# Ten-deep loading of the final sums through the x1 buffer, with four output buffers and a revised tail schedule

A Trainium2 kernel in raw Bass, reviewed for correctness before it was run.

## The reference

~~~python
import numpy as np
import jax
import jax.numpy as jnp
def _softmax(x, axis=-1):
    return jax.nn.softmax(x, axis=axis)
def _gelu(x):
    return jax.nn.gelu(x, approximate=True)
def _silu(x):
    return jax.nn.silu(x)
def _sigmoid(x):
    return jax.nn.sigmoid(x)
def _layernorm(x, axis=-1, eps=1e-05):
    m = jnp.mean(x, axis=axis, keepdims=True)
    v = jnp.var(x, axis=axis, keepdims=True)
    return (x - m) / jnp.sqrt(v + eps)
def _scatter_add(tgt, idx, src, axis=0):
    return tgt.at[idx].add(src)
def _segment_sum(src, seg, n):
    return jax.ops.segment_sum(src, seg, n)
kernel_name = 'mk_seq_postln_d1_jaxref_r8_0fd8a5'
def setup_inputs(seed: int=0):
    np.random.seed(seed)
    _w = jnp.asarray
    def _L0_attn_setup():
        import jax, jax.numpy as jnp
        import numpy as np
        D_MODEL = 128
        D_STATE = 16
        LN_EPS = 1e-05
        def _layernorm(x, w, b):
            mu = jnp.mean(x, axis=-1, keepdims=True)
            var = jnp.mean(jnp.square(x - mu), axis=-1, keepdims=True)
            return (x - mu) * jax.lax.rsqrt(var + LN_EPS) * w + b
        key = jax.random.key(seed)
        ks = jax.random.split(key, 12)
        B, S, D, N = (8, 512, D_MODEL, D_STATE)
        sD = 1.0 / np.sqrt(D)
        sN = 1.0 / np.sqrt(N)
        return {'x': jax.random.normal(ks[0], (B, S, D), dtype=jnp.float32), 'Ws': jax.random.uniform(ks[1], (N, D), jnp.float32, -sD, sD), 'bs': jax.random.uniform(ks[2], (N,), jnp.float32, -sD, sD), 'Wi': jax.random.uniform(ks[3], (N, D), jnp.float32, -sD, sD), 'bi': jax.random.uniform(ks[4], (N,), jnp.float32, -sD, sD), 'Wo': jax.random.uniform(ks[5], (D, N), jnp.float32, -sN, sN), 'bo': jax.random.uniform(ks[6], (D,), jnp.float32, -sN, sN), 'Wg': jax.random.uniform(ks[7], (D, D), jnp.float32, -sD, sD), 'bg': jax.random.uniform(ks[8], (D,), jnp.float32, -sD, sD), 'ln_w': jnp.ones((D,), jnp.float32), 'ln_b': jnp.zeros((D,), jnp.float32), 'A': jax.random.normal(ks[9], (N, N), dtype=jnp.float32) * 0.01}
    _L0_attn_in = _L0_attn_setup()
    def _L0_ffn_setup():
        import jax, jax.numpy as jnp
        import numpy as np
        from jax import lax
        D = 128
        H = 176
        E = 8
        K = 2
        ROUTER_SCALE = 1.0
        def _expert(x, w1, b1, w3, b3, w2, b2):
            h = jax.nn.silu((x @ w1 + b1) * (x @ w3 + b3))
            return h @ w2 + b2
        key = jax.random.key(seed)
        ks = jax.random.split(key, 16)
        s = 0.02
        inp = {'x': jax.random.normal(ks[0], (2, 256, D), dtype=jnp.float32), 'gate_w': jax.random.normal(ks[1], (E, D), dtype=jnp.float32) * s, 'gate_b': jax.random.normal(ks[2], (E,), dtype=jnp.float32) * s, 'w1': jax.random.normal(ks[3], (E, D, H), dtype=jnp.float32) * s, 'b1': jax.random.normal(ks[4], (E, H), dtype=jnp.float32) * s, 'w3': jax.random.normal(ks[5], (E, D, H), dtype=jnp.float32) * s, 'b3': jax.random.normal(ks[6], (E, H), dtype=jnp.float32) * s, 'w2': jax.random.normal(ks[7], (E, H, D), dtype=jnp.float32) * s, 'b2': jax.random.normal(ks[8], (E, D), dtype=jnp.float32) * s, 'sw1': jax.random.normal(ks[9], (D, H), dtype=jnp.float32) * s, 'sb1': jax.random.normal(ks[10], (H,), dtype=jnp.float32) * s, 'sw3': jax.random.normal(ks[11], (D, H), dtype=jnp.float32) * s, 'sb3': jax.random.normal(ks[12], (H,), dtype=jnp.float32) * s, 'sw2': jax.random.normal(ks[13], (H, D), dtype=jnp.float32) * s, 'sb2': jax.random.normal(ks[14], (D,), dtype=jnp.float32) * s}
        return inp
    _L0_ffn_in = _L0_ffn_setup()
    _d = {'L0_attn_x': _L0_attn_in['x'], 'L0_attn_Ws': _L0_attn_in['Ws'], 'L0_attn_bs': _L0_attn_in['bs'], 'L0_attn_Wi': _L0_attn_in['Wi'], 'L0_attn_bi': _L0_attn_in['bi'], 'L0_attn_Wo': _L0_attn_in['Wo'], 'L0_attn_bo': _L0_attn_in['bo'], 'L0_attn_Wg': _L0_attn_in['Wg'], 'L0_attn_bg': _L0_attn_in['bg'], 'L0_attn_ln_w': _L0_attn_in['ln_w'], 'L0_attn_ln_b': _L0_attn_in['ln_b'], 'L0_attn_A': _L0_attn_in['A'], 'L0_ffn_gate_w': _L0_ffn_in['gate_w'], 'L0_ffn_gate_b': _L0_ffn_in['gate_b'], 'L0_ffn_w1': _L0_ffn_in['w1'], 'L0_ffn_b1': _L0_ffn_in['b1'], 'L0_ffn_w3': _L0_ffn_in['w3'], 'L0_ffn_b3': _L0_ffn_in['b3'], 'L0_ffn_w2': _L0_ffn_in['w2'], 'L0_ffn_b2': _L0_ffn_in['b2'], 'L0_ffn_sw1': _L0_ffn_in['sw1'], 'L0_ffn_sb1': _L0_ffn_in['sb1'], 'L0_ffn_sw3': _L0_ffn_in['sw3'], 'L0_ffn_sb3': _L0_ffn_in['sb3'], 'L0_ffn_sw2': _L0_ffn_in['sw2'], 'L0_ffn_sb2': _L0_ffn_in['sb2']}
    _x0 = _d['L0_attn_x']
    _d['L0_attn_x'] = jax.random.normal(jax.random.fold_in(jax.random.key(seed), 1), (32, 256, 128), dtype=_x0.dtype)
    del _x0
    return _d
def reference(L0_attn_x, L0_attn_Ws, L0_attn_bs, L0_attn_Wi, L0_attn_bi, L0_attn_Wo, L0_attn_bo, L0_attn_Wg, L0_attn_bg, L0_attn_ln_w, L0_attn_ln_b, L0_attn_A, L0_ffn_gate_w, L0_ffn_gate_b, L0_ffn_w1, L0_ffn_b1, L0_ffn_w3, L0_ffn_b3, L0_ffn_w2, L0_ffn_b2, L0_ffn_sw1, L0_ffn_sb1, L0_ffn_sw3, L0_ffn_sb3, L0_ffn_sw2, L0_ffn_sb2):
    def _L0_attn_ref(x, Ws, bs, Wi, bi, Wo, bo, Wg, bg, ln_w, ln_b, A):
        import jax, jax.numpy as jnp
        import numpy as np
        D_MODEL = 128
        D_STATE = 16
        LN_EPS = 1e-05
        def _layernorm(x, w, b):
            mu = jnp.mean(x, axis=-1, keepdims=True)
            var = jnp.mean(jnp.square(x - mu), axis=-1, keepdims=True)
            return (x - mu) * jax.lax.rsqrt(var + LN_EPS) * w + b
        B, S, D = x.shape
        residual = x
        xn = _layernorm(x, ln_w, ln_b)
        u = jnp.einsum('bsd,nd->bsn', xn, Ws) + bs + jnp.einsum('bsd,nd->bsn', xn, Wi) + bi
        h0 = jnp.zeros((B, A.shape[0]), x.dtype)
        def step(h, u_t):
            h = jnp.tanh(h @ A.T + u_t)
            return (h, h)
        _, H = jax.lax.scan(step, h0, jnp.swapaxes(u, 0, 1))
        H = jnp.swapaxes(H, 0, 1)
        out = jnp.einsum('bsn,dn->bsd', H, Wo) + bo
        gate = jax.nn.sigmoid(jnp.einsum('bsd,ed->bse', xn, Wg) + bg)
        return out * gate + residual
    def _L0_ffn_ref(x, gate_w, gate_b, w1, b1, w3, b3, w2, b2, sw1, sb1, sw3, sb3, sw2, sb2):
        import jax, jax.numpy as jnp
        import numpy as np
        from jax import lax
        D = 128
        H = 176
        E = 8
        K = 2
        ROUTER_SCALE = 1.0
        def _expert(x, w1, b1, w3, b3, w2, b2):
            h = jax.nn.silu((x @ w1 + b1) * (x @ w3 + b3))
            return h @ w2 + b2
        shape = x.shape
        xf = x.reshape(-1, D)
        T = xf.shape[0]
        scores = jax.nn.softmax(xf @ gate_w.T, axis=-1)
        biased = scores + gate_b
        _, idx = lax.top_k(biased, K)
        w = jnp.take_along_axis(scores, idx, axis=-1) * ROUTER_SCALE
        rw = jnp.zeros((T, E), dtype=xf.dtype).at[jnp.arange(T)[:, None], idx].add(w)
        h = jax.nn.silu((jnp.einsum('td,edh->teh', xf, w1) + b1) * (jnp.einsum('td,edh->teh', xf, w3) + b3))
        oe = jnp.einsum('teh,ehd->ted', h, w2) + b2
        y = jnp.einsum('te,ted->td', rw, oe)
        z = _expert(xf, sw1, sb1, sw3, sb3, sw2, sb2)
        return (y + z).reshape(shape)
    x = L0_attn_x
    x = _layernorm(x + _L0_attn_ref(x, L0_attn_Ws, L0_attn_bs, L0_attn_Wi, L0_attn_bi, L0_attn_Wo, L0_attn_bo, L0_attn_Wg, L0_attn_bg, L0_attn_ln_w, L0_attn_ln_b, L0_attn_A), axis=-1)
    x = _layernorm(x + _L0_ffn_ref(x, L0_ffn_gate_w, L0_ffn_gate_b, L0_ffn_w1, L0_ffn_b1, L0_ffn_w3, L0_ffn_b3, L0_ffn_w2, L0_ffn_b2, L0_ffn_sw1, L0_ffn_sb1, L0_ffn_sw3, L0_ffn_sb3, L0_ffn_sw2, L0_ffn_sb2), axis=-1)
    return x
_drawn_inputs = setup_inputs
def setup_inputs(seed=0):
    import zlib
    import numpy as np
    out = dict(_drawn_inputs(seed))
    spreads = {'L0_attn_ln_w': (1.0, 0.6), 'L0_attn_ln_b': (0.0, 0.8)}
    factors = {'L0_attn_bs': 8.0,
     'L0_attn_bi': 8.0,
     'L0_attn_bg': 8.0,
     'L0_attn_A': 8.0,
     'L0_ffn_gate_w': 8.0,
     'L0_ffn_gate_b': 8.0,
     'L0_ffn_w1': 8.0,
     'L0_ffn_b1': 8.0,
     'L0_ffn_w3': 8.0,
     'L0_ffn_b3': 8.0,
     'L0_ffn_w2': 8.0,
     'L0_ffn_b2': 29.019,
     'L0_ffn_sw1': 8.0,
     'L0_ffn_sb1': 8.0,
     'L0_ffn_sw3': 8.0,
     'L0_ffn_sb3': 8.0,
     'L0_ffn_sw2': 8.0,
     'L0_ffn_sb2': 15.887}
    for name, (base, spread) in spreads.items():
        noise = np.random.default_rng([zlib.crc32(name.encode()), seed]).standard_normal(out[name].shape)
        drawn = base * np.exp(spread * noise) if base else spread * noise
        out[name] = jnp.asarray(drawn.astype(out[name].dtype))
    for name, factor in factors.items():
        out[name] = (out[name] * factor).astype(out[name].dtype)
    return out
~~~

## The kernel before

This version passed the check below.

Parts that the change does not touch are left out, as marked.

~~~python
import concourse.bass as bass
from concourse import mybir
from contextlib import ExitStack
from functools import partial
def rnn_gate_moe_block(nc, x, Ws, bs, Wi, bi, Wo, bo, Wg, bg, ln_w, ln_b, A,
                       gate_w, gate_b, w1, b1, w3, b3, w2, b2, sw1, sb1, sw3, sb3, sw2, sb2, out):
    fp32, bf16, int32 = mybir.dt.float32, mybir.dt.bfloat16, mybir.dt.int32
    ALU, ACT, AX = mybir.AluOpType, mybir.ActivationFunctionType, mybir.AxisListType
    B, S, D = x.shape
    N = A.shape[0]
    E, _, H = w1.shape
    P = 128
    STEPS = 16
    TOK = B * STEPS
    Q = TOK // P
    TILES = S // STEPS
    REST = H - P
    EPS = 1e-5
    FILLER, TAKEN = -2e30, -1e30
    ROUNDER = float(3 * 2 ** 22)
    EARLY = 10
    PAGE, HALF = 2 * P, 2
    PAGES = [-((E * (PAGE - 1) - 2 * TOK * EARLY) // PAGE)]
    PAGES.append((2 * TOK * TILES + E * (PAGE - 1)) // PAGE - PAGES[0])
    PHASES = (EARLY - 1, TILES - 1)
    EARLY_PAGES = (2 * TOK * EARLY + E * (PAGE - 1)) // PAGE
    STRIDE = TOK * TILES + PAGE
    ROW = D + 2
    DEST, GAIN = D, D + 1
    SLOTS_OUT = 2 * TOK * TILES
    W1A, W3A, WB, W2A, W2B, WIDE = 0, P, 2 * P, 3 * P, 4 * P, 5 * P
    BIAS = WB + REST
    REST3 = 64
    NARROW = 66
    ONE, LARGE = 64, 64.0
    AT = dict(load=-56, in_stats=-44, in_rstd=-42, in_scale=-34, in_norm=-23, xnT=-18, xnT_out=-16, gate=-14, gate_out=-12, u=-4,
              ho=16, og=19, ogT=21, x1=23, mid_stats=25, mid_root0=26, mid_root1=27, mid_root2=28,
              mid_norm0=31, mid_norm1=33, second=34, x1T=36, x1T_out=38, logits=42, logits_out=43, shared=39)
    AT_OWN = {
# ... lines 40 to 44 left out
                 mid_norm1=24, second=24, x1T=25, x1T_out=26, logits=28, logits_out=28)}
    GROUPS = [(0, 1), (2, 3), (4, 5), (6, 7), (8, 9), (10, 11), (12, 13), (14, 15)]
    ROUTE = dict(top=46, tanh=48, exp=49, score=51, best=53, take=55, choose=57, rank=61, place=63, weigh=66, count=65, table=67, ends=67, sums=72, passed=75, jumped=75, pages=78, rest=80, scatter=66)
    ROUTE_LATE = {
        9: dict(top=46, tanh=47, exp=48, score=50, best=52, take=54, choose=56, rank=61, place=63, weigh=65, count=65, table=67, ends=67, sums=72, passed=75, jumped=75, pages=78, rest=80, scatter=65),
        11: dict(top=46, tanh=48, exp=50, score=52, best=54, take=56, choose=59, rank=65, place=67, weigh=70, count=70, table=71, ends=71, sums=71, passed=71, jumped=71, pages=71, rest=73, scatter=71),
        13: dict(top=44, tanh=45, exp=46, score=46, best=47, take=47, choose=48, rank=49, place=50, weigh=50, count=50, table=50, ends=50, sums=50, passed=50, jumped=50, pages=50, rest=52, scatter=52),
        15: dict(top=28, tanh=28, exp=29, score=29, best=30, take=30, choose=31, rank=32, place=32, weigh=33, count=33, table=34, ends=35, sums=36, passed=37, jumped=38, pages=40, rest=40, scatter=34)}
    RATE = {9: 0.5, 11: 2, 13: 2, 15: 2}
    PAD_AT, PAGES_FROM = 277, 250
    SWITCH = 280
    LOOK = 4
    NX, NW, NH, NY, NT, NE, NL, NG, NS, NP, NB = 10, 7, 3, 5, 5, 8, 5, 3, 3, 3, 4
    APART, FILL, AFTER, BETWEEN = 0, 0, 6, 3
    STAGES = ("T", "xT", "w3a", "w1a", "wb", "t3a", "za", "t3b", "zb", "silu", "down", "down_too", "out", "send")
    SPARSE = dict(zip(STAGES, (0, 0, 1, 2, 4, 2, 4, 8, 9, 12, 15, 16, 20, 21)))
    HOLE = dict(zip(STAGES, (0, 0, 1, 1, 2, 2, 3, 3, 4, 5, 7, 7, 9, 10)))
    DENSE = dict(zip(STAGES, (0, 0, 1, 1, 1, 1, 1, 1, 1, 1, 3, 3, 3, 4)))
    def at(what, k):
        return STEPS * k + AT_OWN.get(k, AT)[what]
    def routed(what, b):
        k = GROUPS[b][-1]
        return STEPS * k + ROUTE_LATE.get(k, ROUTE)[what]
    def event(what, n, after=0):
        found = [k for k in range(TILES) if at(what, k) == n - after]
        return found[0] if found else None
    def group(what, n):
        found = [b for b in range(len(GROUPS)) if routed(what, b) == n]
        return found[0] if found else None
    def group_of(k):
        return next(b for b, tiles in enumerate(GROUPS) if k in tiles)
    def closes(b):
# ... lines 77 to 97 left out
    UNITS = lay_out_units()
    UNIT_AT = {unit[0]: u for u, unit in enumerate(UNITS)}
    SHARED_UNIT = {unit[2:4]: u for u, unit in enumerate(UNITS) if unit[1] == "shared"}
    UNIT_OF_PAGE = {unit[2]: u for u, unit in enumerate(UNITS) if unit[1] == "page"}
    BASE_PAGE = [0, PAGES[0]]
    LATE = min(k for k in range(TILES) if at("x1T", k) >= STEPS * TILES)
    LATE_GROUP = min(b for b in range(len(GROUPS)) if routed("rank", b) > at("x1", LATE))
    HELD = [(at("x1T", k), at("x1T_out", k) + 1) for k in range(LATE)]
# ... lines 106 to 147 left out
    SLOT = lay_out_stages()
    def stage(what, n):
        return [u for u, slot in enumerate(SLOT) if slot[what] == n]
    def units_at(n, *whats):
        return [u for u, slot in enumerate(SLOT) if any(slot[what] == n for what in whats)]
    def pages_at(what, n):
        return [(u, UNITS[u][2]) for u in stage(what, n) if UNITS[u][1] == "page"]
    TWO_BANKS = [u for u, unit in enumerate(UNITS) if SWITCH <= unit[0] <= UNITS[UNIT_OF_PAGE[sum(PAGES) - 1]][0]]
    SECOND = set(TWO_BANKS[1::2])
    def before_in_bank(u):
        return max([v for v in range(u) if (v in SECOND) == (u in SECOND)], default=-1)
    def page_start(j):
        return UNITS[UNIT_OF_PAGE[j]][0]
    LOAD_AT = []
    for j in range(sum(PAGES)):
        n = page_start(j) - LOOK
        if j >= NW:
            n = max(n, SLOT[UNIT_OF_PAGE[j - NW]]["down_too"])
        if j >= NX:
            n = max(n, SLOT[UNIT_OF_PAGE[j - NX]]["send"])
        LOAD_AT.append(max(n, LOAD_AT[-1]) if LOAD_AT else n)
    SOON, GAP = 6, 4
    STORED = [SLOT[UNIT_OF_PAGE[j - 1]]["send"] for j in (EARLY_PAGES, sum(PAGES))]
    SUM_AT = {k: STORED[0] + 4 + GAP * k for k in range(SOON)}
    SUM_AT.update({k: SUM_AT[SOON - 1] + 1 + 2 * (k - SOON) for k in range(SOON, EARLY)})
    SUM_AT.update({k: SUM_AT[EARLY - 1] + 3 * (k - EARLY + 1) for k in range(EARLY, TILES)})
    SUM_SOON = dict(load=-2, add=0, add_too=1, stats=2, stats_too=3, root0=4, root1=5, root2=6, scale=7, norm0=8, norm1=9, store=11)
    SUM_LAST = dict(load=-5, add=0, fold=1, add_too=2, stats=3, stats_too=3, rstd=4, scale=6, norm0=7, norm1=8, store=9)
    def sum_slot(k, what):
        if what == "load" and SOON <= k < EARLY:
            return SUM_AT[k - NL] + 5
        if what == "load" and k >= EARLY:
            return SUM_AT[k - NL] + 6
        return SUM_AT[k] + (SUM_SOON if k < SOON else SUM_LAST).get(what, END)
    def summed(n, what):
        return [k for k in range(TILES) if n == sum_slot(k, what)]
    BEGIN, END = -48, max(SUM_AT.values()) + 14
    def scatters(n):
        found = []
        for b, tiles in enumerate(GROUPS):
            first = routed("scatter", b)
            rate = RATE.get(tiles[-1], 0.5)
            if n >= first:
                found += [(b, i) for i in range(2 * Q * len(tiles)) if n == first + int(i / rate)]
        return found
    xv = x.rearrange("b (k tq q) d -> k b tq (q d)", tq=STEPS // Q, q=Q)
    ov = out.rearrange("b (k tq q) d -> k b tq (q d)", tq=STEPS // Q, q=Q)
    with ExitStack() as ctx:
        def sb(name, shape, dt=fp32):
            return ctx.enter_context(nc.sbuf_tensor(name, shape, dt))
        def pb(name, shape=(P, TOK)):
            return ctx.enter_context(nc.psum_tensor(name, list(shape), fp32))
        def sem(name):
            return ctx.enter_context(nc.semaphore(name))
        xs = nc.dram_tensor("xs", (E * STRIDE + PAGE, ROW), fp32).ap()
        ys = nc.dram_tensor("ys", (SLOTS_OUT + PAGE, D), fp32).ap()
        packed = nc.dram_tensor("packed", (E, P, WIDE), fp32).ap()
# ... lines 205 to 239 left out
        NORMS = {"in": 2, "mid": 2, "out": 3}
# ... lines 241 to 245 left out
        J = 2 * Q
# ... lines 247 to 262 left out
        end_f = sb("end_f", [1, E])
        page_expert = [sb(f"page_expert{c}", [1, PAGES[c]], int32) for c in range(2)]
        page_first = [sb(f"page_first{c}", [1, PAGES[c]], int32) for c in range(2)]
        page_end = sb("page_end", [1, E], int32)
        short, room, done, behind = sb("short", [1, E]), sb("room", [1, E]), sb("done", [1, E + 1]), sb("behind", [1, E])
        rest, left = sb("rest", [1, E]), sb("left", [1, 2 * E])
        done2, behind2, turn0 = sb("done2", [1, E + 1]), sb("behind2", [1, E]), sb("turn0", [1, 1])
        xp = [sb(f"xp{i}", [P, HALF, ROW]) for i in range(NX)]
        t3a, t3b = [sb(f"t3a{i}", [P, PAGE]) for i in range(2)], [sb(f"t3b{i}", [REST, PAGE]) for i in range(2)]
        z, hid = [sb(f"z{i}", [P, 2 * PAGE]) for i in range(2)], [sb(f"hid{i}", [P, 2 * PAGE]) for i in range(NH)]
        yp = [sb(f"yp{i}", [P, HALF, D]) for i in range(NY)]
        yl = [weights[:, 0:E, :].rearrange("p e f -> p (e f)")[:, i * 2 * TOK:(i + 1) * 2 * TOK].rearrange(
            "p (q c d) -> p q c d", q=Q, c=2) for i in range(NL)]
        passed, jump = ([wp[i][0:1, 0:PAGES[0] * E].rearrange("p (j e) -> p j e", e=E),
                         weights[0:1, 2 * i:2 * i + 2, :].rearrange("p a f -> p (a f)")[:, 0:PAGES[1] * 2 * E].rearrange("p (j e) -> p j e", e=2 * E)]
                        for i in range(2))
        FOLD = 3
        ysum = [sb(f"ysum{i}", [P, Q - FOLD, D]) for i in range(2)]
        yo, yn = xt[0:4], [xt[4], xn, x1r[0]]
        pu = [pb(f"pu{i}") for i in range(2)]
        pm = pb("pm")
        pt, p1, p3, ph, py = pb("pt"), pb("p1"), pb("p3"), pb("ph"), pb("py")
        po = [pu[0], pu[1], pm, pt]
        p1s, p3s, pys = (p1, pu[0]), (p3, pu[1]), (py, pm)
        def of_unit(banks, u):
            return banks[u in SECOND]
        def transposer(k):
            return pt if k < LATE else pu[k % 2]
        def ranker(b):
            return pt if b < LATE_GROUP else pu[LATE % 2]
        vectors_loaded, biases_loaded, rows_zeroed = sem("vectors_loaded"), sem("biases_loaded"), sem("rows_zeroed")
# ... lines 294 to 313 left out
        count_ps, table_step, table_ready = sem("count_ps"), sem("table_step"), sem("table_ready")
        ends_ready = sem("ends_ready")
        dest_made, pad_made, pad_stored = sem("dest_made"), sem("pad_made"), sem("pad_stored")
        xs_scattered = [sem(f"xs_scattered{b}") for b in range(len(GROUPS))]
        xp_loaded, wp_loaded = [sem(f"xp_loaded{i}") for i in range(NX)], [sem(f"wp_loaded{i}") for i in range(NW)]
        xpT_ps, xpT_ready, w3_ps = sem("xpT_ps"), sem("xpT_ready"), sem("w3_ps")
        t3a_ready, t3b_ready = sem("t3a_ready"), sem("t3b_ready")
        za_ready, zb_ready, hid_ready, down_ps = sem("za_ready"), sem("zb_ready"), sem("hid_ready"), sem("down_ps")
        w1_ps, wb_ps = sem("w1_ps"), sem("wb_ps")
        evacuated, y_scattered = sem("evacuated"), [sem(f"y_scattered{i}") for i in range(NY)]
        yl_loaded, ysum_ready, yo_ready = [sem(f"yl_loaded{i}") for i in range(NL)], sem("ysum_ready"), sem("yo_ready")
        po_ps = sem("po_ps")
        out_stored = [sem(f"out_stored{i}") for i in range(3)]
        consts_set = sem("consts_set")
        block = ctx.enter_context(nc.Block())
        def wait(eng, s, v):
            if v > 0:
                eng.wait_ge(s, v)
        def step_cols(t):
            tq, q = divmod(t, Q)
            return slice(q * P + tq, (q + 1) * P, STEPS // Q)
        def x1_rows(k, c):
            first = (k % NE) * 2 * Q + c * Q
            return x1[:, first:first + Q, 0:D]
        def summed_rows(i, q):
            return po[i % 4][:, q * D:(q + 1) * D] if q < FOLD and i >= SOON else yo[i % 4][:, q, :]
        def on_pool(w, turn):
            return turn - SOON if w == "out" else turn
        def of_sum(k):
            return slice(FOLD if k >= SOON else 0, Q)
        def kept_of(k):
            return len(range(k, APART - 1, -NE))
        def x1T_half(k, h):
            return x1T[h][k if h else k % NS][:, :]
        def scattered(b):
            return 16 * 2 * Q * len(GROUPS[b])
        TABLE, ROOT, THIRD = 23, 8, 0.375 ** 0.5
        b_of_phase = [group_of(k) for k in PHASES]
        IDLE = {-19: 12, -10: 4}
        GUESS = float(0x5f3759df)
# ... lines 354 to 356 left out
        def _(sp):
            def one_row(v):
                return v.rearrange("(a d) -> a d", a=1)
            def load_x(k):
                if k >= NT:
                    sp.wait_ge(v_ready, k - NT + 1)
                sp.dma_start(xt[k % NT][:, :, :].rearrange("p q d -> p (q d)"), xv[k]).then_inc(x_loaded[k % NT], 16)
            load_x(0)
            for dst, src in ((ws_t, Ws), (wi_t, Wi), (a_t, A), (wg_t, Wg)):
# ... lines 366 to 394 left out
            def load_page(j, c):
                i = j - BASE_PAGE[c]
                if i == 0:
# ... lines 398 to 400 left out
                    for b in range(group_of(EARLY) if c else 0, len(GROUPS) if c else group_of(EARLY)):
                        sp.wait_ge(xs_scattered[b], scattered(b))
                if j == 0:
                    sp.wait_ge(packed_stored, 16)
                first = sp.value_load(page_first[c][0:1, i:i + 1], min_val=0, max_val=E * STRIDE)
                if j >= NX:
                    sp.wait_ge(y_scattered[j % NY], page_done(j - NX))
                sp.dma_start(xp[j % NX][:, :, :].rearrange("p h f -> p (h f)"),
                             xs[bass.ds(first, PAGE), :].rearrange("(p h) f -> p (h f)", h=HALF)).then_inc(xp_loaded[j % NX], 16)
                expert = sp.value_load(page_expert[c][0:1, i:i + 1], min_val=0, max_val=E - 1)
                if j >= NW:
                    sp.wait_ge(down_ps, UNIT_OF_PAGE[j - NW] + 1)
                sp.dma_start(wp[j % NW][:, :], packed[bass.ds(expert, 1)].rearrange("a p f -> (a p) f")).then_inc(wp_loaded[j % NW], 16)
            loads = [(LOAD_AT[j], j, c) for c in range(2) for j in range(BASE_PAGE[c], BASE_PAGE[c] + PAGES[c])]
            for n in range(BEGIN, END):
# ... lines 416 to 422 left out
                    sp.wait_ge(pad_made, 3)
                    sp.dma_start(xs[E * STRIDE:E * STRIDE + PAGE, :].rearrange("(p h) f -> p (h f)", h=HALF),
                                 pad[:, :, :].rearrange("p h f -> p (h f)")).then_inc(pad_stored, 16)
                if PAD_AT <= n < PAD_AT + E:
                    pad_behind(n - PAD_AT)
                for _, j, c in [load for load in loads if load[0] == n]:
                    load_page(j, c)
                for k in summed(n, "load"):
                    if k in (0, EARLY):
                        for i in range(NY):
                            last = max(j for j in range(sum(PAGES) if k else EARLY_PAGES) if j % NY == i)
                            sp.wait_ge(y_scattered[i], page_done(last))
                    wait(sp, ysum_ready, k - NL + 1)
                    wait(sp, po_ps, k - NL + 1 - SOON)
                    sp.dma_start(yl[k % NL][:, :, :, :].rearrange("p q c d -> p (q c d)"),
                                 ys[2 * TOK * k:2 * TOK * (k + 1), :].rearrange("(p r) d -> p (r d)", p=P)).then_inc(yl_loaded[k % NL], 16)
                for k in summed(n, "store"):
                    i = k
                    sp.wait_ge(normed["out"], i + 1)
                    sp.dma_start(ov[k], yn[i % 3][:, :, :].rearrange("p q d -> p (q d)")).then_inc(out_stored[i % 3], 16)
                k = event("second", n)
                if k is not None:
                    sp.wait_ge(normed["mid"], k + 1)
                    sp.dma_start(x1_rows(k, 1), x1_rows(k, 0)).then_inc(second_copied[k % NE], 16)
                    if k >= APART:
                        sp.dma_start(yb[k][:, HALF:Q, :], x1_rows(k, 0)[:, HALF:Q, :]).then_inc(half_kept[k % NE], 16)
            for i in range(3):
                sp.wait_ge(out_stored[i], 16 * len(range(i, TILES, 3)))
        @block.gpsimd
        def _(g):
            g.memset(ident[:, :], 0.0).then_inc(pool_step, 1)
            g.wait_ge(pool_step, 1)
            g.affine_select(out=ident[:, :], in_=ident[:, :], compare_op=ALU.not_equal, fill=1.0,
                            base=0, pattern=[[-1, P]], channel_multiplier=1).then_inc(id_made, 1)
            g.memset(neghalf[:, :], -0.5).then_inc(const_made, 1)
            g.wait_ge(const_made, 1)
            def constants():
                g.memset(bz[:, :, E:2 * E], FILLER)
                g.memset(best[:, :, 2:8], FILLER)
                g.memset(pad[:, :, 0:D], 0.0).then_inc(pad_made, 1)
# ... lines 463 to 472 left out
                g.affine_select(out=tri_f[:, :], in_=tri_f[:, :], compare_op=ALU.is_ge, fill=0.0,
                                base=-1, pattern=[[1, P]], channel_multiplier=-1).then_inc(consts_set, 1)
            def rsqrt(w, turn):
                i = turn % NORMS[w]
                g.wait_ge(ve_ready[w], turn + 1)
                wait(g, normed[w], turn - NORMS[w] + 1)
                g.tensor_tensor(out=rstd[w][i][:, :], in0=ve[w][i][:, :], in1=neghalf[:, :], op=ALU.pow).then_inc(pool_r[w], 1)
            def scatter_in(b, i):
                t, rest = divmod(i, 2 * Q)
                c, q = divmod(rest, Q)
                k = GROUPS[b][t]
                if i == 0:
                    g.wait_ge(gain_ready, b + 1)
                    g.wait_ge(dest_made, GROUPS[b][-1] + 1)
                    for tile in GROUPS[b]:
                        g.wait_ge(second_copied[tile % NE], 16 * (tile // NE + 1))
                r = (k % NE) * 2 * Q + c * Q + q
                g.indirect_dma_start(out=xs[:, :],
                                     out_offset=bass.IndirectOffsetOnAxis(ap=place_i[b % NB][:, c, t * Q + q:t * Q + q + 1], axis=0),
                                     in_=x1[:, r, :], in_offset=None).then_inc(xs_scattered[b], 16)
            def scatter_out(j):
                g.wait_ge(evacuated, UNIT_OF_PAGE[j] + 1)
                for h in range(HALF):
                    g.indirect_dma_start(out=ys[:, :],
                                         out_offset=bass.IndirectOffsetOnAxis(ap=xp[j % NX][:, h, DEST:DEST + 1].bitcast(int32), axis=0),
                                         in_=yp[j % NY][:, h, :], in_offset=None,
                                         bounds_check=SLOTS_OUT - 1, oob_is_err=False).then_inc(y_scattered[j % NY], 16)
            for n in range(BEGIN, END):
                k = event("in_rstd", n)
# ... lines 502 to 506 left out
                if k is not None:
                    if k >= NE:
                        g.wait_ge(xs_scattered[group_of(k - NE)], scattered(group_of(k - NE)))
                    first = (k % NE) * 2 * Q
                    dest = x1[:, first:first + 2 * Q, DEST].bitcast(int32).rearrange("p (c q) -> p c q", c=2)
                    g.iota(dest, pattern=[[1, 2], [2, Q]], base=2 * TOK * k, channel_multiplier=2 * Q).then_inc(dest_made, 1)
                for b, i in scatters(n):
                    if i and n < STEPS * TILES:
# ... lines 515 to 521 left out
        def _(act):
            act.wait_ge(rows_zeroed, 1)
            for r, src in enumerate((bg, ln_w, ln_b, bs, bi)):
                act.dma_start(vrow[r:r + 1, 0:src.shape[0]], src.rearrange("(a d) -> a d", a=1)).then_inc(vectors_loaded, 16)
            act.wait_ge(const_made, 1)
            nc.scalar.activation(primer[:, :], neghalf[:, :], ACT.Silu)
            def normalize(w, turn, src, dst, groups):
                i = turn % NORMS[w]
                act.wait_ge(shift_ready[w], turn + 1)
                for q in groups:
                    ins = nc.scalar.activation(dst[:, q, :], src(q), ACT.Identity, scale=rstd[w][i][:, q:q + 1],
                                               bias=shift[w][i][:, q:q + 1])
                if groups[-1] == Q - 1:
                    ins.then_inc(normed[w], 1)
            def bias_of(u, col, height, base=0):
                if UNITS[u][1] == "shared":
                    return weights[base:base + height, E, BIAS + col:BIAS + col + 1]
                return wp[UNITS[u][2] % NW][base:base + height, BIAS + col:BIAS + col + 1]
            def third_a(u):
                wait(act, za_ready, u - 1)
                act.wait_ge(w3_ps, u + 1)
                nc.scalar.activation(t3a[u % 2][:, :], of_unit(p3s, u)[:, 0:PAGE], ACT.Identity, bias=bias_of(u, 1, P)).then_inc(t3a_ready, 1)
            def third_b(u):
                wait(act, zb_ready, u - 1)
                act.wait_ge(wb_ps, u + 1)
                nc.scalar.activation(t3b[u % 2][:, :], ph[REST3:REST3 + REST, 0:PAGE], ACT.Identity,
                                     bias=bias_of(u, 3, REST, REST3)).then_inc(t3b_ready, 1)
            def silu(u):
                wait(act, down_ps, u - NH + 1)
                act.wait_ge(za_ready, u + 1)
                act.wait_ge(zb_ready, u + 1)
                nc.scalar.activation(hid[u % NH][:, :], z[u % 2][:, :], ACT.Silu).then_inc(hid_ready, 1)
            for n in range(BEGIN, END):
                if n == at("xnT_out", 0):
                    act.wait_ge(state_weights_ready, 1)
                if 0 <= n < STEPS * TILES:
                    k, t = divmod(n, STEPS)
                    c = step_cols(t)
                    act.wait_ge(h_ps, n + 1)
                    nc.scalar.activation(hT[k % 2][0:N, c], pu[k % 2][0:N, c], ACT.Tanh, bias=bu[:, 0:1]).then_inc(h_ready, 1)
                for q in range(Q):
                    k = event("in_norm", n, q)
                    if k is not None:
                        wait(act, xnT_ps, k)
                        normalize("in", k, lambda q: xt[k % NT][:, q, :], xn, (q,))
                for h in range(2):
                    cols = slice(h * PAGE, (h + 1) * PAGE)
                    k = event("xnT_out", n, h)
                    if k is not None:
                        act.wait_ge(xnT_ps, k + 1)
                        ins = nc.scalar.activation(xnT[k % 2][:, cols], pm[:, cols], ACT.Identity, scale=lnw, bias=lnb)
                        if h:
                            ins.then_inc(xnT_ready, 1)
                    k = event("gate_out", n, h)
                    if k is not None:
                        act.wait_ge(gate_ps, k + 1)
                        wait(act, og_ready, k - NG + 1)
                        ins = nc.scalar.activation(gth[k % NG][:, cols], pm[:, cols], ACT.Tanh, scale=0.5, bias=bgh[:, 0:1])
                        if h:
                            ins.then_inc(gate_ready, 1)
                    k = event("x1T_out", n, h)
                    if k is not None:
                        act.wait_ge(x1T_ps, k + 1)
                        if k >= NS and h == 0:
                            act.wait_ge(lg_ps, k - NS + 1)
                            act.wait_ge(wb_ps, SHARED_UNIT[k - NS, 0] + 1)
                        ins = nc.scalar.activation(x1T_half(k, h), transposer(k)[:, cols], ACT.Identity)
                        if h:
                            ins.then_inc(x1T_ready, 1)
                b = group("tanh", n)
                if b is not None:
                    act.wait_ge(route_step, 22 * b + 2)
                    j = Q * len(GROUPS[b])
                    nc.scalar.activation(ex8["th"][:, 0:j, :], ex8["ls"][:, 0:j, :], ACT.Tanh, scale=0.125).then_inc(th_ready, 1)
                for u, j in pages_at("xT", n):
                    act.wait_ge(xpT_ps, j + 1)
                    if j >= NP:
                        act.wait_ge(wb_ps, UNIT_OF_PAGE[j - NP] + 1)
                    nc.scalar.activation(xpT[j % NP][:, :], pt[:, 0:PAGE], ACT.Identity).then_inc(xpT_ready, 1)
                for u in units_at(n, "t3a", "t3b", "silu"):
                    if SLOT[u]["t3a"] == n:
                        third_a(u)
                    if SLOT[u]["t3b"] == n:
                        third_b(u)
                    if SLOT[u]["silu"] == n:
                        silu(u)
                for h in range(2):
                    for k in summed(n, f"norm{h}"):
                        i = k
                        if h == 0:
                            wait(act, out_stored[i % 3], 16 * (i // 3))
                        for q in (2 * h, 2 * h + 1):
                            normalize("out", i, lambda q: summed_rows(i, q), yn[i % 3], (q,))
        @block.vector
        def _(v):
            count_of = [0]
            def link(ins):
                count_of[0] += 1
                ins.then_inc(setup_dve, 1)
                v.wait_ge(setup_dve, count_of[0])
            tt = nc.vector.tensor_tensor
            nc.vector.memset(vrow[:, :], 0.0)
            nc.vector.memset(brow[:, :], 0.0)
            nc.vector.memset(woT[:, :], 0.0).then_inc(rows_zeroed, 1)
            nc.vector.memset(ones[:, :], 1.0)
# ... lines 627 to 661 left out
            def expert_biases():
# ... lines 663 to 666 left out
                nc.vector.tensor_copy(weights[:, :, BIAS:BIAS + 4],
                                      ph[:, 0:4 * (E + 1)].rearrange("p (r e) -> p e r", r=4)).then_inc(biases_ready, 1)
            def moments(w, src, turn, parts=(0, 1)):
                i = turn % NORMS[w]
                for h in parts:
# ... lines 672 to 675 left out
                ins.then_inc(bn_done[w], 1)
                v.wait_ge(bn_done[w], turn + 1)
                for q in range(Q):
                    ins = nc.vector.bn_aggr(out=mv[w][i][:, q, :], in_=stats[w][i][:, q, :])
                ins.then_inc(mv_ready[w], 1)
                v.wait_ge(mv_ready[w], turn + 1)
                if w == "mid":
                    nc.vector.tensor_scalar(out=ve[w][i][:, :], in0=mv[w][i][:, :, 1], scalar1=4 * EPS, scalar2=None,
                                            op0=ALU.add).then_inc(ve_ready[w], 1)
                else:
                    wait(v, pool_r[w], on_pool(w, turn - NORMS[w]) + 1)
                    nc.vector.tensor_scalar(out=ve[w][i][:, :], in0=mv[w][i][:, :, 1], scalar1=EPS, scalar2=None,
                                            op0=ALU.add).then_inc(ve_ready[w], 1)
            def scale(w, turn):
                i = turn % NORMS[w]
                if on_pool(w, turn) < 0:
                    v.wait_ge(root_step[w], ROOT * (turn + 1))
                else:
                    v.wait_ge(pool_r[w], on_pool(w, turn) + 1)
                wait(v, normed[w], turn - NORMS[w] + 1)
                nc.vector.scalar_tensor_tensor(out=shift[w][i][:, :], in0=mv[w][i][:, :, 0], scalar=-1.0,
                                               in1=rstd[w][i][:, :], op0=ALU.mult, op1=ALU.mult).then_inc(shift_ready[w], 1)
            def newton(w, k, part):
                i = k % NORMS[w]
# ... lines 700 to 702 left out
                if part == 0:
                    v.wait_ge(ve_ready[w], k + 1)
                    wait(v, normed[w], k - NORMS[w] + 1)
                    nc.vector.tensor_scalar(out=y.bitcast(int32), in0=ve_.bitcast(int32), scalar1=-0.5, scalar2=GUESS,
                                            op0=ALU.mult, op1=ALU.add).then_inc(root_step[w], 1)
# ... lines 708 to 959 left out
            for n in range(BEGIN, END):
# ... lines 961 to 1048 left out
                for k in summed(n, "add_too"):
                    i = k
                    part = of_sum(k)
                    v.wait_ge(ysum_ready, i + 1)
                    wait(v, normed["out"], i - 3)
                    tt(out=yo[i % 4][:, part, :], in0=ysum[i % 2][:, :, :] if k >= SOON else yo[i % 4][:, :, :], in1=yb[k][:, part, :],
                       op=ALU.add).then_inc(yo_ready, 1)
                for k in summed(n, "stats"):
                    i = k
                    v.wait_ge(yo_ready, i + 1)
                    wait(v, po_ps, i + 1 - SOON)
                    moments("out", lambda q: summed_rows(i, q), i, (0,))
                for k in summed(n, "stats_too"):
# ... lines 1062 to 1066 left out
        def _(pe):
# ... lines 1068 to 1108 left out
            def bank_left(u):
                if u == min(SECOND):
                    pe.wait_ge(v_ready, TILES)
                    pe.wait_ge(lg_ready, TILES)
                    pe.wait_ge(x1T_ready, TILES)
                    pe.wait_ge(place_ready, len(GROUPS))
                    pe.wait_ge(table_step, TABLE + 1)
            def up_w3(u):
# ... lines 1117 to 1122 left out
                else:
                    pe.wait_ge(wp_loaded[a % NW], 16 * (a // NW + 1))
                    pe.wait_ge(xpT_ready, a + 1)
                bank_left(u)
# ... lines 1127 to 1136 left out
            def down(u, h):
                w = unit_of(u)[0]
                wait(pe, evacuated, before_in_bank(u) + 1)
                pe.wait_ge(hid_ready, u + 1)
                o = of_unit(pys, u)[:, h * D:(h + 1) * D]
                nc.tensor.matmul(o, hid[u % NH][:, h * P:(h + 1) * P], w[:, W2A:W2A + D], start=True, stop=False)
                ins = nc.tensor.matmul(o, hid[u % NH][:, PAGE + h * P:PAGE + (h + 1) * P], w[:, W2B:W2B + D], start=False, stop=True)
                if h == HALF - 1:
                    ins.then_inc(down_ps, 1)
            def first_after(what, then, k):
                return sum(at(what, i) < at(then, k) for i in range(TILES))
            def transposer_free(n):
# ... lines 1149 to 1153 left out
            def late_bank_free(n):
                pe.wait_ge(v_ready, LATE + 1)
                if at("x1T", LATE) < n:
                    pe.wait_ge(x1T_ready, LATE + 1)
                wait(pe, place_ready, sum(routed("rank", b) < n for b in range(len(GROUPS))))
            def hold_clock(times):
                for _ in range(times):
                    nc.tensor.matmul(py[:, 0:PAGE], ones[:, :], ones[:, :].unsqueeze(1).to_broadcast([P, HALF, P]), start=True, stop=True)
            def last_sum(k):
                i = k
                if i == SOON:
                    pe.wait_ge(xpT_ready, sum(PAGES))
                    pe.wait_ge(t3a_ready, max(SECOND) + 1)
                    pe.wait_ge(za_ready, max(SECOND) + 1)
                    pe.wait_ge(evacuated, max(SECOND) + 1)
                pe.wait_ge(yl_loaded[i % NL], 16 * (i // NL + 1))
                pe.wait_ge(evacuated, max(SHARED_UNIT[k, h] for h in range(HALF)) + 1)
                wait(pe, normed["out"], i - 3)
                bank = po[i % 4][:, 0:FOLD * D].rearrange("p (q d) -> p q d", q=FOLD)
                nc.tensor.matmul(bank, ident[:, :], yl[i % NL][:, 0:FOLD, 0, :], start=True, stop=False)
                nc.tensor.matmul(bank, ident[:, :], yl[i % NL][:, 0:FOLD, 1, :], start=False, stop=False)
                nc.tensor.matmul(bank, ident[:, :], yb[k][:, 0:FOLD, :], start=False, stop=True).then_inc(po_ps, 1)
            first_down = SLOT[0]["down"]
            for n in range(BEGIN, END):
                if n < first_down:
                    hold_clock(IDLE.get(n, 0) if n < 0 else 2 if n < 16 else 1)
                if n == 1:
                    other_weights()
                if 0 <= n < STEPS * TILES:
                    k, t = divmod(n, STEPS)
# ... lines 1184 to 1193 left out
                if k is not None:
                    pe.wait_ge(normed["in"], k + 1)
                    wait(pe, lg_ready, first_after("logits", "xnT", k))
                    wait(pe, gate_ready, first_after("gate", "xnT", k))
# ... lines 1198 to 1203 left out
                if k is not None:
                    nc.tensor.matmul(pm[:, PAGE:TOK], wgT[:, :], xnT[k % 2][:, PAGE:TOK], start=True, stop=True).then_inc(gate_ps, 1)
                k = event("u", n)
                if k is not None:
# ... lines 1208 to 1222 left out
                if k is not None:
                    nc.tensor.matmul(pu[k % 2][:, PAGE:TOK], woT[:, :], hT[k % 2][:, PAGE:TOK], start=True, stop=True).then_inc(ho_ps, 1)
                k = event("ogT", n)
                if k is not None:
# ... lines 1227 to 1229 left out
                if k is not None:
                    pe.wait_ge(normed["mid"], k + 1)
                    if k < LATE:
                        transposer_free(n)
# ... lines 1234 to 1262 left out
                for u, j in pages_at("T", n):
                    pe.wait_ge(xp_loaded[j % NX], 16 * (j // NX + 1))
                    transposer_free(n)
                    wait(pe, xpT_ready, j)
# ... lines 1267 to 1278 left out
_INS = ["x", "Ws", "bs", "Wi", "bi", "Wo", "bo", "Wg", "bg", "ln_w", "ln_b", "A"]
_FFN = ["gate_w", "gate_b", "w1", "b1", "w3", "b3", "w2", "b2", "sw1", "sb1", "sw3", "sb3", "sw2", "sb2"]
def kernel(**inputs):
# ... lines 1282 to 1287 left out
    for name in [f"L0_attn_{n}" for n in _INS] + [f"L0_ffn_{n}" for n in _FFN]:
        a = _np.ascontiguousarray(inputs[name])
        arrays[f"in_{name}"] = a
        args.append(nc.dram_tensor(f"in_{name}", a.shape, _mybir.dt.from_np(a.dtype), kind="ExternalInput").ap())
    shape = arrays["in_L0_attn_x"].shape
    args.append(nc.dram_tensor("out", shape, _mybir.dt.float32, kind="ExternalOutput").ap())
# ... lines 1294 to 1297 left out
~~~

## The change

The tail that adds the two expert rows per token to the kept residual is to stop waiting for load buffers. Five more `yl` slots are laid over the x1 storage of tiles 8 to 12, which is dead by then, so tiles 5 to 9 can be loaded as soon as the last page has been fetched. A fourth output buffer in `x1r[1]` loosens the wait between normalising and storing. Tile 5 takes its reciprocal root from GpSimd instead of the Newton steps, and TensorE waits for an earlier tile's normalisation only where a PSUM bank is really used again.

~~~diff
--- before.py
+++ after.py
@@ -53,9 +53,10 @@
     RATE = {9: 0.5, 11: 2, 13: 2, 15: 2}
     PAD_AT, PAGES_FROM = 277, 250
     SWITCH = 280
     LOOK = 4
-    NX, NW, NH, NY, NT, NE, NL, NG, NS, NP, NB = 10, 7, 3, 5, 5, 8, 5, 3, 3, 3, 4
+    NX, NW, NH, NY, NT, NE, NL, NG, NS, NP, NB = 10, 7, 3, 5, 5, 8, 10, 3, 3, 3, 4
+    NYL, NYN = 5, 4
     APART, FILL, AFTER, BETWEEN = 0, 0, 6, 3
     STAGES = ("T", "xT", "w3a", "w1a", "wb", "t3a", "za", "t3b", "zb", "silu", "down", "down_too", "out", "send")
     SPARSE = dict(zip(STAGES, (0, 0, 1, 2, 4, 2, 4, 8, 9, 12, 15, 16, 20, 21)))
     HOLE = dict(zip(STAGES, (0, 0, 1, 1, 2, 2, 3, 3, 4, 5, 7, 7, 9, 10)))
@@ -166,19 +167,26 @@
         if j >= NX:
             n = max(n, SLOT[UNIT_OF_PAGE[j - NX]]["send"])
         LOAD_AT.append(max(n, LOAD_AT[-1]) if LOAD_AT else n)
     SOON, GAP = 6, 4
+    END_OF_ALL = 10 ** 6
     STORED = [SLOT[UNIT_OF_PAGE[j - 1]]["send"] for j in (EARLY_PAGES, sum(PAGES))]
     SUM_AT = {k: STORED[0] + 4 + GAP * k for k in range(SOON)}
     SUM_AT.update({k: SUM_AT[SOON - 1] + 1 + 2 * (k - SOON) for k in range(SOON, EARLY)})
     SUM_AT.update({k: SUM_AT[EARLY - 1] + 3 * (k - EARLY + 1) for k in range(EARLY, TILES)})
     SUM_SOON = dict(load=-2, add=0, add_too=1, stats=2, stats_too=3, root0=4, root1=5, root2=6, scale=7, norm0=8, norm1=9, store=11)
+    ROOTS = SOON - 1
+    SUM_TURN = dict(root0=END_OF_ALL, root1=END_OF_ALL, root2=END_OF_ALL, rstd=4, scale=6, norm0=7, norm1=8, store=11)
     SUM_LAST = dict(load=-5, add=0, fold=1, add_too=2, stats=3, stats_too=3, rstd=4, scale=6, norm0=7, norm1=8, store=9)
     def sum_slot(k, what):
-        if what == "load" and SOON <= k < EARLY:
-            return SUM_AT[k - NL] + 5
+        if what == "load" and NYL <= k < EARLY:
+            return max(LOAD_AT[-1] + 1, sum_slot(NYL - 1, "load")) + k - NYL
         if what == "load" and k >= EARLY:
-            return SUM_AT[k - NL] + 6
+            return sum_slot((k - EARLY) // 2 + 3, "store") - 1
+        if what == "store" and k == 3:
+            return max(SUM_AT[k] + SUM_SOON[what], STORED[1] + 2)
+        if k == ROOTS and what in SUM_TURN:
+            return SUM_AT[k] + SUM_TURN[what]
         return SUM_AT[k] + (SUM_SOON if k < SOON else SUM_LAST).get(what, END)
     def summed(n, what):
         return [k for k in range(TILES) if n == sum_slot(k, what)]
     BEGIN, END = -48, max(SUM_AT.values()) + 14
@@ -271,15 +279,17 @@
         t3a, t3b = [sb(f"t3a{i}", [P, PAGE]) for i in range(2)], [sb(f"t3b{i}", [REST, PAGE]) for i in range(2)]
         z, hid = [sb(f"z{i}", [P, 2 * PAGE]) for i in range(2)], [sb(f"hid{i}", [P, 2 * PAGE]) for i in range(NH)]
         yp = [sb(f"yp{i}", [P, HALF, D]) for i in range(NY)]
         yl = [weights[:, 0:E, :].rearrange("p e f -> p (e f)")[:, i * 2 * TOK:(i + 1) * 2 * TOK].rearrange(
-            "p (q c d) -> p q c d", q=Q, c=2) for i in range(NL)]
+            "p (q c d) -> p q c d", q=Q, c=2) for i in range(NYL)]
+        yl += [x1[:, 0:5 * 2 * Q, :].rearrange("p r f -> p (r f)")[:, i * 2 * TOK:(i + 1) * 2 * TOK].rearrange(
+            "p (q c d) -> p q c d", q=Q, c=2) for i in range(NL - NYL)]
         passed, jump = ([wp[i][0:1, 0:PAGES[0] * E].rearrange("p (j e) -> p j e", e=E),
                          weights[0:1, 2 * i:2 * i + 2, :].rearrange("p a f -> p (a f)")[:, 0:PAGES[1] * 2 * E].rearrange("p (j e) -> p j e", e=2 * E)]
                         for i in range(2))
         FOLD = 3
         ysum = [sb(f"ysum{i}", [P, Q - FOLD, D]) for i in range(2)]
-        yo, yn = xt[0:4], [xt[4], xn, x1r[0]]
+        yo, yn = xt[0:4], [xt[4], xn, x1r[0], x1r[1]]
         pu = [pb(f"pu{i}") for i in range(2)]
         pm = pb("pm")
         pt, p1, p3, ph, py = pb("pt"), pb("p1"), pb("p3"), pb("ph"), pb("py")
         po = [pu[0], pu[1], pm, pt]
@@ -322,9 +332,9 @@
         w1_ps, wb_ps = sem("w1_ps"), sem("wb_ps")
         evacuated, y_scattered = sem("evacuated"), [sem(f"y_scattered{i}") for i in range(NY)]
         yl_loaded, ysum_ready, yo_ready = [sem(f"yl_loaded{i}") for i in range(NL)], sem("ysum_ready"), sem("yo_ready")
         po_ps = sem("po_ps")
-        out_stored = [sem(f"out_stored{i}") for i in range(3)]
+        out_stored = [sem(f"out_stored{i}") for i in range(NYN)]
         consts_set = sem("consts_set")
         block = ctx.enter_context(nc.Block())
         def wait(eng, s, v):
             if v > 0:
@@ -337,9 +347,9 @@
             return x1[:, first:first + Q, 0:D]
         def summed_rows(i, q):
             return po[i % 4][:, q * D:(q + 1) * D] if q < FOLD and i >= SOON else yo[i % 4][:, q, :]
         def on_pool(w, turn):
-            return turn - SOON if w == "out" else turn
+            return turn - ROOTS if w == "out" else turn
         def of_sum(k):
             return slice(FOLD if k >= SOON else 0, Q)
         def kept_of(k):
             return len(range(k, APART - 1, -NE))
@@ -431,24 +441,30 @@
                     if k in (0, EARLY):
                         for i in range(NY):
                             last = max(j for j in range(sum(PAGES) if k else EARLY_PAGES) if j % NY == i)
                             sp.wait_ge(y_scattered[i], page_done(last))
+                    if k == NYL:
+                        for b in range(group_of(8), group_of(12) + 1):
+                            sp.wait_ge(xs_scattered[b], scattered(b))
+                        sp.wait_ge(evacuated, SHARED_UNIT[12, 0] + 1)
+                        for tile in range(max(8, APART), 13):
+                            sp.wait_ge(half_kept[tile % NE], 16 * kept_of(tile))
                     wait(sp, ysum_ready, k - NL + 1)
                     wait(sp, po_ps, k - NL + 1 - SOON)
                     sp.dma_start(yl[k % NL][:, :, :, :].rearrange("p q c d -> p (q c d)"),
                                  ys[2 * TOK * k:2 * TOK * (k + 1), :].rearrange("(p r) d -> p (r d)", p=P)).then_inc(yl_loaded[k % NL], 16)
                 for k in summed(n, "store"):
                     i = k
                     sp.wait_ge(normed["out"], i + 1)
-                    sp.dma_start(ov[k], yn[i % 3][:, :, :].rearrange("p q d -> p (q d)")).then_inc(out_stored[i % 3], 16)
+                    sp.dma_start(ov[k], yn[i % NYN][:, :, :].rearrange("p q d -> p (q d)")).then_inc(out_stored[i % NYN], 16)
                 k = event("second", n)
                 if k is not None:
                     sp.wait_ge(normed["mid"], k + 1)
                     sp.dma_start(x1_rows(k, 1), x1_rows(k, 0)).then_inc(second_copied[k % NE], 16)
                     if k >= APART:
                         sp.dma_start(yb[k][:, HALF:Q, :], x1_rows(k, 0)[:, HALF:Q, :]).then_inc(half_kept[k % NE], 16)
             for i in range(3):
-                sp.wait_ge(out_stored[i], 16 * len(range(i, TILES, 3)))
+                sp.wait_ge(out_stored[i], 16 * len(range(i, TILES, NYN)))
         @block.gpsimd
         def _(g):
             g.memset(ident[:, :], 0.0).then_inc(pool_step, 1)
             g.wait_ge(pool_step, 1)
@@ -608,11 +624,11 @@
                 for h in range(2):
                     for k in summed(n, f"norm{h}"):
                         i = k
                         if h == 0:
-                            wait(act, out_stored[i % 3], 16 * (i // 3))
+                            wait(act, out_stored[i % NYN], 16 * (i // NYN))
                         for q in (2 * h, 2 * h + 1):
-                            normalize("out", i, lambda q: summed_rows(i, q), yn[i % 3], (q,))
+                            normalize("out", i, lambda q: summed_rows(i, q), yn[i % NYN], (q,))
         @block.vector
         def _(v):
             count_of = [0]
             def link(ins):
@@ -1167,9 +1183,10 @@
                     pe.wait_ge(za_ready, max(SECOND) + 1)
                     pe.wait_ge(evacuated, max(SECOND) + 1)
                 pe.wait_ge(yl_loaded[i % NL], 16 * (i // NL + 1))
                 pe.wait_ge(evacuated, max(SHARED_UNIT[k, h] for h in range(HALF)) + 1)
-                wait(pe, normed["out"], i - 3)
+                if i - 4 >= SOON:
+                    pe.wait_ge(normed["out"], i - 3)
                 bank = po[i % 4][:, 0:FOLD * D].rearrange("p (q d) -> p q d", q=FOLD)
                 nc.tensor.matmul(bank, ident[:, :], yl[i % NL][:, 0:FOLD, 0, :], start=True, stop=False)
                 nc.tensor.matmul(bank, ident[:, :], yl[i % NL][:, 0:FOLD, 1, :], start=False, stop=False)
                 nc.tensor.matmul(bank, ident[:, :], yb[k][:, 0:FOLD, :], start=False, stop=True).then_inc(po_ps, 1)
~~~

## The check

The check is the build for the chip, then a run in the instruction-level simulator with its race detector on. The run must end, and the outputs must be finite and agree with the reference within bounds. The ways it can end:

A. it passes
B. a data race: two accesses to the same memory (SBUF, PSUM or DRAM) that nothing orders, a PSUM bank conflict among them
C. a semaphore race: a wait that different increments can meet, or an increment or clear that is not ordered with a wait and can change what the wait sees
D. deadlock or hang: instructions wait on each other for ever, whether the build finds the cycle, the simulator stops, or the run times out
E. NaN or inf turns up in an output or on the way
F. wrong values: finite, but they differ from the reference by more than the check allows
G. a read of memory that was never written or still holds another tile's data, or an access out of bounds
H. the build refuses the kernel: no space, an operand or instruction that the hardware rules do not allow, or a check of the builder such as low-precision accumulation
I. the chip stops the program with an error

## The review, before the run

Sizes: TOK=512, Q=4, TILES=16, PAGES=[33, 38], EARLY_PAGES=47. Write S0 and S1 for `STORED`. `SUM_AT` is then S0+4…24 for tiles 0–5, S0+25…31 for 6–9 and S0+34…49 for 10–15.

**x1 as `yl[5..9]`.** The view takes 5·1024=5120 of 40·130=5200 floats, so it stays inside slots 0–4, last held by tiles 8–12.
- Scatter reads are closed by the full `xs_scattered` totals of groups 4–6. Pool waited on `second_copied`, `gain_ready` and `dest_made` before those scatters, so the x1 writers are covered too.
- The `half_kept` copies are waited for at 16·2, the whole count for those slots.
- TensorE's transposes and the first-half evacuation are covered by `evacuated, SHARED_UNIT[12, 0] + 1`. This needs shared units in tile order; the layout code is not shown.
- A deadlock would need unit (12,0) to evacuate after DVE's add of tile 5 at S0+24. Tile 12's shared work is due near slot 231 by the default table, and page 46 is sent well after 280. All page loads precede this wait in SP's program.

**Reuse of `yl`.** Tiles 10–15 reuse slots 0–5, read before only by DVE for tiles 0–5. `wait(sp, ysum_ready, k - NL + 1)` asks for 1…6, which matches. The `po_ps` argument is never positive, and no PE-read slot is reloaded. Semaphore values are 16, then 32 in slots 0–5.

**Load order.** Only k==EARLY waits for all pages' `y_scattered`, so load 12 must not come before load 10. Load 10 is at max(S0+27, S1+2)−1 and load 12 at S0+30. The old `last_sum(6)` already waited for `evacuated` of the last SECOND unit at about S0+25 or 26 without deadlock. That bounds S1 near S0+28, so the order holds.

**Tile 5 on Pool.** `on_pool` gives 0 for turn 5. `rstd` falls at S0+28, after `ve` at S0+27 and before `scale` at S0+30. The Newton slots are END_OF_ALL, so `root_step` stops at 40 and nobody asks for more. `ve` reuse at turn 8 now waits `pool_r` ≥ 1. `rstd[2]` is guarded by `normed` ≥ 3. Tile 5's `normed` increment (slot 32) precedes tile 6's (33).

**PSUM.** Tiles 6–9 are first users of pm, pt, pu[0] and pu[1] as sum banks. The waits at `i == SOON` on `xpT_ready`, `t3a_ready`, `za_ready` and `evacuated` cover the former readers. From tile 10 on, `normed["out"] >= i-3` covers tile i−4.

**Output buffers.** ACT waits `out_stored[i % NYN]` at 16·(i//4). Tile 7 needs store 3 (at most about S0+30) at ACT slot 34, tile 8 needs store 4 (31) at 36, and tile 9 needs store 5 (35) at 38. Store 6 is issued before store 5 without a cycle. `x1r[1]` is free: `shift_ready` from DVE follows its last mid-layer use. Its shape and count are hidden, but two ring entries fit NORMS mid=2.

**End of kernel, least trusted.** The final loop is still `for i in range(3)`, while there are four semaphores. Each of the three waits for 64, but `out_stored[3]` is not waited for. Tiles 3, 7 and 11 are covered through ACT's reuse waits; the store of tile 15 is not. On the chip, the program can finish with this store in flight, because by the Trainium skill's "DMA: Bandwidth & Descriptors" only the full increment means the data has landed. In the simulator no later instruction touches those bytes or reuses `yn[3]`, so there is no second access to race with. A simulator that drains its queues before comparing delivers the right values. If it stopped early, the tile would be NaN; if the block end cleared semaphores, the increment could be reported.

Numerics change only in tile 5's root, by a method already used for later tiles.

Chances: A 0.64, B 0.11, C 0.09, D 0.06, E 0.04, F 0.03, G 0.01, H 0.01, I 0.01.

Forecast: A

## The result

The version failed with a semaphore race.

~~~text
SemaphoreRace: The program ends on core 0 but no engine of the core is ordered after these semaphore increments. Wait for each on core 0 before the program ends (a plain Pool drain also waits for Pool's own DMAs):
  semaphore $243 out_stored3: SP (I-2474) (incremented it to 64)
~~~

## The repair

A later version passed the same check. Against the failing version:

~~~diff
--- before.py
+++ after.py
@@ -169,19 +169,19 @@
         LOAD_AT.append(max(n, LOAD_AT[-1]) if LOAD_AT else n)
     SOON, GAP = 6, 4
     END_OF_ALL = 10 ** 6
     STORED = [SLOT[UNIT_OF_PAGE[j - 1]]["send"] for j in (EARLY_PAGES, sum(PAGES))]
     SUM_AT = {k: STORED[0] + 4 + GAP * k for k in range(SOON)}
     SUM_AT.update({k: SUM_AT[SOON - 1] + 1 + 2 * (k - SOON) for k in range(SOON, EARLY)})
     SUM_AT.update({k: SUM_AT[EARLY - 1] + 3 * (k - EARLY + 1) for k in range(EARLY, TILES)})
     SUM_SOON = dict(load=-2, add=0, add_too=1, stats=2, stats_too=3, root0=4, root1=5, root2=6, scale=7, norm0=8, norm1=9, store=11)
     ROOTS = SOON - 1
-    SUM_TURN = dict(root0=END_OF_ALL, root1=END_OF_ALL, root2=END_OF_ALL, rstd=4, scale=6, norm0=7, norm1=8, store=11)
+    SUM_TURN = dict(root0=END_OF_ALL, root1=END_OF_ALL, root2=END_OF_ALL, rstd=4, scale=6, norm0=7, norm1=8, store=9)
     SUM_LAST = dict(load=-5, add=0, fold=1, add_too=2, stats=3, stats_too=3, rstd=4, scale=6, norm0=7, norm1=8, store=9)
     def sum_slot(k, what):
         if what == "load" and NYL <= k < EARLY:
             return max(LOAD_AT[-1] + 1, sum_slot(NYL - 1, "load")) + k - NYL
         if what == "load" and k >= EARLY:
             return sum_slot((k - EARLY) // 2 + 3, "store") - 1
         if what == "store" and k == 3:
             return max(SUM_AT[k] + SUM_SOON[what], STORED[1] + 2)
         if k == ROOTS and what in SUM_TURN:
@@ -456,19 +456,19 @@
                     i = k
                     sp.wait_ge(normed["out"], i + 1)
                     sp.dma_start(ov[k], yn[i % NYN][:, :, :].rearrange("p q d -> p (q d)")).then_inc(out_stored[i % NYN], 16)
                 k = event("second", n)
                 if k is not None:
                     sp.wait_ge(normed["mid"], k + 1)
                     sp.dma_start(x1_rows(k, 1), x1_rows(k, 0)).then_inc(second_copied[k % NE], 16)
                     if k >= APART:
                         sp.dma_start(yb[k][:, HALF:Q, :], x1_rows(k, 0)[:, HALF:Q, :]).then_inc(half_kept[k % NE], 16)
-            for i in range(3):
+            for i in range(NYN):
                 sp.wait_ge(out_stored[i], 16 * len(range(i, TILES, NYN)))
         @block.gpsimd
         def _(g):
             g.memset(ident[:, :], 0.0).then_inc(pool_step, 1)
             g.wait_ge(pool_step, 1)
             g.affine_select(out=ident[:, :], in_=ident[:, :], compare_op=ALU.not_equal, fill=1.0,
                             base=0, pattern=[[-1, P]], channel_multiplier=1).then_inc(id_made, 1)
             g.memset(neghalf[:, :], -0.5).then_inc(const_made, 1)
             g.wait_ge(const_made, 1)
~~~

## Which parts matter

Each of these was run through the same check:

- only the part of the repair at lines 178 to 178 (from `SUM_TURN = dict(root0=END_OF_ALL, root1=END_OF_ALL, root2=END_OF_ALL, `) of the failing version: failed with a semaphore race, as before
- only the part of the repair at lines 465 to 465 (from `for i in range(3):`) of the failing version: passed the check

## Why

The change goes from three output buffers to four. It sets `NYL, NYN = 5, 4`, makes `out_stored = [sem(f"out_stored{i}") for i in range(NYN)]`, and stores tile `i` with `.then_inc(out_stored[i % NYN], 16)`. In the loop at the end of SP's program the step inside the wait became `NYN`, but the bound of the loop did not:

`for i in range(3):`
`sp.wait_ge(out_stored[i], 16 * len(range(i, TILES, NYN)))`

With `TILES` at 16, each semaphore serves four tiles. `out_stored[3]` serves tiles 3, 7, 11 and 15, so their stores bring it to 16, 32, 48 and 64.

The waits on it are in ACT's program: `wait(act, out_stored[i % NYN], 16 * (i // NYN))`.
- Tile 3 asks for 0, and the helper `wait` issues nothing for 0.
- Tile 7 asks for 16.
- Tile 11 asks for 32.
- Tile 15 asks for 48.

No tile 19 exists to ask for 64. SP's final loop asks for 64 on `out_stored[0]`, `out_stored[1]` and `out_stored[2]` only. The last increment of `out_stored[3]`, from the store of tile 15, therefore has no wait on any engine.

This is what the tool prints: `out_stored3: SP (I-2474) (incremented it to 64)`, with no engine ordered after it when the program ends. The earlier values 16, 32 and 48 are not listed, which agrees with ACT's three waits. The other three semaphores also reach 64 and are not listed, because the final loop waits for them.

The version before had three semaphores and three trips. Its waits were for 96, 80 and 80, the full counts, so every store was waited for.

The repair's `for i in range(NYN):` adds the fourth trip, which waits for 64 on `out_stored[3]`. SP then ends only after the output of tile 15 has completed. This cures the fault rather than silencing the check, since it supplies the missing ordering. The run with this line alone passed.

The other line of the repair changes `store=11` to `store=9` in `SUM_TURN`. It moves the store of tile 5 from slot 35 to slot 33 after `STORED[0]`, ahead of tile 6's store at 34. Through `sum_slot((k - EARLY) // 2 + 3, "store") - 1` it also moves the loads of tiles 14 and 15 two slots earlier. The run with this line alone failed as before, so it has nothing to do with the fault.

Since the one-line version passed, the rest of the change needs no other correction for this check: the loads over `x1`, the tile 5 root on GpSimd and the looser TensorE wait. The evidence does not show whether the output of tile 15 would have been right had the checker not stopped the run.

## On a chip

It could do harm: the instruction streams can end while the store of tile 15 is still moving, and by the Trainium skill's "DMA: Bandwidth & Descriptors" only the full completion count means that all the data has landed. Nothing shown says whether the runtime waits for outstanding DMAs before the host reads the output, so stale rows in tile 15 are possible but not established.

## The review in hindsight

The review named the cause and chose another letter. It wrote that the final loop "is still `for i in range(3)`, while there are four semaphores", and that the store of tile 15 is not covered. It called this the least trusted place, yet gave A 0.64 and C 0.09.

The step that went wrong is what was drawn from "In the simulator no later instruction touches those bytes or reuses `yn[3]`, so there is no second access to race with." The sentence is right about data. Letting it settle the matter assumes that an unwaited increment matters only if a later instruction uses the same memory. By the tool message, an engine of the core must also be ordered after the increment of this store before the program ends, and C covers an increment that is not ordered with a wait. The review came near this with "if the block end cleared semaphores, the increment could be reported", but left it as a remote case.

The code gave a hint before any run. In the passing version the same loop waited for the full total of each of its semaphores after all other work, although nothing later in SP's program used the buffers. Its only purpose was to order the end of the program after the stores. Leaving one semaphore out breaks that purpose directly.

The rest of the review reached the right result: the version with only the loop corrected passed, so for this check its other suspicions were rightly closed, though a pass does not prove each step of the argument.

## What to carry to other kernels

When the number of buffers in a ring changes, check every place that counts them: the list of semaphores, the modulo, the wait before reuse, and the bound of the drain loop at the end. For each semaphore of the ring, compare its last increment with the largest value any engine waits for. In a ring like this one, the wait before reuse does not cover the last store out of each buffer, so the end of the program must wait for it even though no later instruction touches the data.
